# A change to a kernel

A Trainium2 kernel in raw Bass. Each change is traced through the code before it is run; then its result is given, and at the end why.

## The inputs

From the reference program:

~~~python
kernel_name = 'mk_cond_seq_d1_seqx_r2_3b6518'
_drawn_inputs = setup_inputs
def setup_inputs(seed: int=0):
    np.random.seed(seed)
    _w = jnp.asarray
    def _rec_inputs():
        import jax
        import jax.numpy as jnp
        _rk = jax.random.key(seed)
        x = -0.000125 + 0.9999 * jax.random.normal(jax.random.fold_in(_rk, 1), (4, 1024, 1024), jnp.float32)
        _lenS = 1024 - jax.random.randint(jax.random.fold_in(_rk, 7), (4,), 0, max(1, 1024 // 4) + 1, jnp.int32)
        _lenS2 = 1024 - jax.random.randint(jax.random.fold_in(_rk, 8), (4,), 0, max(1, 1024 // 4) + 1, jnp.int32)
        cond_2048 = 0.00782532 + 1.00527 * jax.random.normal(jax.random.fold_in(_rk, 11), (4, 1024), jnp.float32)
        return (x, cond_2048)
    x, cond_2048 = _rec_inputs()
    def _L0_cond_setup():
        import jax, jax.numpy as jnp
        import numpy as np
        B, T, LATENT, FFN, TEMB = (4, 2048, 128, 512, 1024)
        D = 8 * LATENT
        LN_EPS = 1e-05
        def _layernorm(h, g, b):
            mu = jnp.mean(h, axis=-1, keepdims=True)
            var = jnp.mean(jnp.square(h - mu), axis=-1, keepdims=True)
            return (h - mu) * jax.lax.rsqrt(var + LN_EPS) * g + b
        key = jax.random.key(seed)
        ks = jax.random.split(key, 12)
        s1 = 1.0 / np.sqrt(LATENT)
        s2 = 1.0 / np.sqrt(FFN)
        sd = 1.0 / np.sqrt(D)
        st = 1.0 / np.sqrt(TEMB)
        return {'x': jax.random.normal(ks[0], (B, T, D), dtype=jnp.float32), 'emb': jax.random.normal(ks[1], (B, TEMB), dtype=jnp.float32), 'W1': jax.random.uniform(ks[2], (8, LATENT, FFN), jnp.float32, -s1, s1), 'b1': jax.random.uniform(ks[3], (8, FFN), jnp.float32, -s1, s1), 'W2': jax.random.uniform(ks[4], (8, FFN, LATENT), jnp.float32, -s2, s2), 'b2': jax.random.uniform(ks[5], (8, LATENT), jnp.float32, -s2, s2), 'emb_W': jax.random.uniform(ks[6], (TEMB, 2 * D), jnp.float32, -st, st), 'emb_b': jax.random.uniform(ks[7], (2 * D,), jnp.float32, -st, st), 'ln_g': jnp.ones((D,), jnp.float32), 'ln_b': jnp.zeros((D,), jnp.float32), 'out_W': jax.random.uniform(ks[8], (D, D), jnp.float32, -sd, sd), 'out_b': jax.random.uniform(ks[9], (D,), jnp.float32, -sd, sd)}
    _L0_cond_all = _L0_cond_setup()
    _L0_cond_in = {k: v for k, v in _L0_cond_all.items() if k in ('W1', 'b1', 'W2', 'b2', 'emb_W', 'emb_b', 'ln_g', 'ln_b', 'out_W', 'out_b')}
    del _L0_cond_all
    return {'x': x, 'cond_2048': cond_2048, 'L0_cond_W1': _L0_cond_in['W1'], 'L0_cond_b1': _L0_cond_in['b1'], 'L0_cond_W2': _L0_cond_in['W2'], 'L0_cond_b2': _L0_cond_in['b2'], 'L0_cond_emb_W': _L0_cond_in['emb_W'], 'L0_cond_emb_b': _L0_cond_in['emb_b'], 'L0_cond_ln_g': _L0_cond_in['ln_g'], 'L0_cond_ln_b': _L0_cond_in['ln_b'], 'L0_cond_out_W': _L0_cond_in['out_W'], 'L0_cond_out_b': _L0_cond_in['out_b']}
def setup_inputs(seed=0):
    import zlib
    import numpy as np
    out = dict(_drawn_inputs(seed))
    spreads = {'L0_cond_ln_g': (1.0, 0.2), 'L0_cond_ln_b': (0.0, 0.1)}
    factors = {'L0_cond_emb_b': 6.371, 'L0_cond_out_b': 3.407}
    for name, (base, spread) in spreads.items():
        noise = np.random.default_rng([zlib.crc32(name.encode()), seed]).standard_normal(out[name].shape)
        drawn = base * np.exp(spread * noise) if base else spread * noise
        out[name] = jnp.asarray(drawn.astype(out[name].dtype))
    for name, factor in factors.items():
        out[name] = (out[name] * factor).astype(out[name].dtype)
    return out
~~~

## The kernel

This version passes the check below.

~~~python
from contextlib import ExitStack
import concourse.bass as bass
from concourse import mybir
P = 128
F32 = mybir.dt.float32
F32R = mybir.dt.float32r
ALU = mybir.AluOpType
ACT = mybir.ActivationFunctionType
BANK = 512
LN_EPS = 1e-5
def cond_ffn_program(nc, x, cond, W1, b1, W2, b2, emb_W, emb_b, ln_g, ln_b, out_W, out_b, out):
    B, T, D = x.shape
    G, L, FF = W1.shape
    C = FF // P
    KE = cond.shape[1] // P
    NE = emb_W.shape[1] // P
    TA = T
    SUB = TA // P
    NA = B * T // TA
    TB = BANK
    H = TA // TB
    NB = B * T // TB
    SB = TB // P
    K = G * C
    assert L == P and D == G * L and TA == 2 * BANK and D == 2 * BANK and G % 2 == 0 and C == 4
    y_scratch = nc.dram_tensor("y_scratch", [NB, P, G, TB], F32, kind="Internal").ap()
    R_B1 = 0
    R_B2 = R_B1 + G * C
    R_EB = R_B2 + G
    R_G = R_EB + NE
    R_B = R_G + G
    R_C = R_B + G
    ROWS = R_C + B * KE
    assert ROWS <= P
    with ExitStack() as ctx:
        def sb(name, shape, dt=F32, scope=ctx):
            return scope.enter_context(nc.sbuf_tensor(name, shape, dt))
        def sem(name):
            return ctx.enter_context(nc.semaphore(name))
        psum = ctx.enter_context(nc.psum_tensor("psum", [P, 8, BANK], F32))
        oW_hi = sb("oW_hi", [P, G, D], F32R)
        oW_lo = sb("oW_lo", [P, G, D], F32R)
        ident = sb("ident", [P, P])
        cols = sb("cols", [P, ROWS])
        ones_r = sb("ones_r", [P, P], F32R)
        eps = sb("eps", [P, 1])
        stat = sb("stat", [P, TB])
        sum_hi = sb("sum_hi", [P, TB], F32R)
        sum_lo = sb("sum_lo", [P, TB], F32R)
        cond_silu = sb("cond_silu", [P, KE, 32])
        emb_rows = sb("emb_rows", [P, BANK])
        vec_rows = emb_rows[:, 0:P]
        emb = sb("emb", [P, NE, B])
        mod_a = sb("mod_a", [P, B, G])
        mod_c = sb("mod_c", [P, B, G])
        mod_t = sb("mod_t", [P, B, G])
        with ExitStack() as a:
            W = sb("W", [P, G, 4, FF], F32R, a)
            xT_hi = sb("xT_hi", [P, 2, TA], F32R, a)
            xT_lo = sb("xT_lo", [P, 2, TA], F32R, a)
            g_raw = sb("g_raw", [P, 2, TA], F32, a)
            g_hi = sb("g_hi", [P, 2, TA], F32R, a)
            g_lo = sb("g_lo", [P, 2, TA], F32R, a)
            xT_raw = sb("xT_raw", [P, TA], F32, a)
            xin = sb("xin", [P, 2, SUB, P], F32, a)
            y_stage = sb("y_stage", [P, 2, TA], F32, a)
            wraw = sb("wraw", [P, 2, 2 * FF], F32, a)
            assert D == 2 * FF == KE * P
        with ExitStack() as b:
            yb0 = sb("yb0", [P, G, TB], F32, b)
            sq0 = sb("sq0", [P, G, TB], F32, b)
            s_hi0 = sb("s_hi0", [P, G, TB], F32R, b)
            sq = sb("sq", [P, G, TB], F32, b)
            yb1 = sb("yb1", [P, G, TB], F32, b)
            s_hi1 = sb("s_hi1", [P, G, TB], F32R, b)
            s_lo1 = sb("s_lo1", [P, G, TB], F32R, b)
            res = sb("res", [P, 2, D], F32, b)
            out_b_all = sb("out_b_all", [P, D], F32, b)
        with ExitStack() as b:
            sb("below_s_lo0", [P, G, TB], F32, b)
            s_lo0 = sb("s_lo0", [P, G, TB], F32R, b)
        yb = (yb0, yb1)
        s_hi = (s_hi0, s_hi1)
        s_lo = (s_lo0, s_lo1)
        W1_HI, W1_LO, W2_HI, W2_LO = range(4)
        HG = G // 2
        sp_waits = sem("sp_waits")
        ident_zeroed = sem("ident_zeroed")
        ident_ready = sem("ident_ready")
        vec_landed = sem("vec_landed")
        vec_turned = sem("vec_turned")
        cols_ready = sem("cols_ready")
        ones_set = sem("ones_set")
        ones_ready = sem("ones_ready")
        wraw_landed = [sem(f"wraw_landed{s}") for s in range(2)]
        w_hi_done = sem("w_hi_done")
        w_split0 = sem("w_split0")
        aw_hi_done = sem("aw_hi_done")
        pw_split = sem("pw_split")
        silu_cond_done = sem("silu_cond_done")
        cond_zeroed = sem("cond_zeroed")
        emb_landed = sem("emb_landed")
        emb_chunk = sem("emb_chunk")
        emb_copied = sem("emb_copied")
        emb_turned = sem("emb_turned")
        mod_step = sem("mod_step")
        x_landed = [sem(f"x_landed{s}") for s in range(2)]
        xT_psum = sem("xT_psum")
        xraw_done = sem("xraw_done")
        xhi_done = sem("xhi_done")
        xlo_done = sem("xlo_done")
        s1_done = sem("s1_done")
        gelu_done = sem("gelu_done")
        ghi_done = sem("ghi_done")
        glo_done = sem("glo_done")
        s2_done = sem("s2_done")
        y_psum_free = sem("y_psum_free")
        y_staged = sem("y_staged")
        y_stored = [sem(f"y_stored{s}") for s in range(2)]
        y0_landed = sem("y0_landed")
        y0_sum = sem("y0_sum")
        y0_split = sem("y0_split")
        y0_stat = sem("y0_stat")
        y0_mean = sem("y0_mean")
        y0_centred = sem("y0_centred")
        y0_squared = sem("y0_squared")
        y0_var = sem("y0_var")
        y0_std = sem("y0_std")
        y0_rstd = sem("y0_rstd")
        y0_normed = sem("y0_normed")
        y0_silu = sem("y0_silu")
        y0_shi = sem("y0_shi")
        y0_slo = sem("y0_slo")
        y_landed = [sem(f"y_landed{s}") for s in range(2)]
        tree = sem("tree")
        sum_split = sem("sum_split")
        stat_psum = sem("stat_psum")
        centred = sem("centred")
        squared = sem("squared")
        std_done = sem("std_done")
        rstd_done = sem("rstd_done")
        normed = sem("normed")
        silu_done = sem("silu_done")
        shi_done = sem("shi_done")
        slo_done = sem("slo_done")
        proj_done = sem("proj_done")
        out_b_landed = sem("out_b_landed")
        res_landed = [sem(f"res_landed{s}") for s in range(2)]
        res_biased = sem("res_biased")
        out_ready = sem("out_ready")
        out_stored = [sem(f"out_stored{s}") for s in range(2)]
        def ring(s):
            return psum[:, 2 * s:2 * s + 2, :].rearrange("p b n -> p (b n)")
        def y_psum(s):
            return psum[:, 4 + 2 * s:6 + 2 * s, :].rearrange("p b n -> p (b n)")
        proj = [ring(0), ring(1)]
        mean_ps = psum[:, 4]
        var_ps = psum[:, 5]
        K_EMB = list(range(2, K - 2, 3))[:KE]
        K_TURN = K_EMB[-1] + 2
        K_Y0, K_MEAN, K_VAR = 8, 15, 24
        assert len(K_EMB) == KE and NE == 4 * BANK // P
        def ring_plan(last):
            uses = [("S", 0), ("S", 1)]
            for k in range(K):
                if k % C == 0 and not (last and k // C + 1 == G):
                    uses.append(("T", k // C + 1))
                if last and k in K_EMB:
                    uses.append(("E", K_EMB.index(k)))
                if last and k == K_TURN:
                    uses.append(("F", 0))
                if last and k == K_MEAN:
                    uses.append(("M", 0))
                if last and k == K_VAR:
                    uses.append(("V", 0))
                if not (last and k + 2 >= K):
                    uses.append(("S", k + 2))
            slot = {u: (j + 1) % 2 for j, u in enumerate(uses)}
            before = {u: uses[j - 2] for j, u in enumerate(uses) if j >= 2}
            return slot, before
        PLAN = {last: ring_plan(last) for last in (False, True)}
        x_cols = x.rearrange("b (s p) (g l) -> b g p s l", p=P, l=L)
        y_out = y_scratch.rearrange("(i h) p g t -> i g p h t", h=H)
        oW_rows = out_W.rearrange("(g p) n -> g p n", p=P)
        ROWS_PER_BLOCK = G // (NA - 2)
        assert ROWS_PER_BLOCK == 4 and C == 4
        def load_weights(engine, m):
            s = m % 2
            engine.dma_start(wraw[:, s, 0:FF], W1[m]).then_inc(wraw_landed[s], 16)
            engine.dma_start(wraw[:, s, FF:2 * FF].rearrange("p (c l) -> p c l", c=C),
                             W2[m].rearrange("(c p) l -> p c l", p=P)).then_inc(wraw_landed[s], 16)
        x_rows = x.rearrange("b (h s p) d -> (b h) s p d", p=P, s=SB)
        out_rows = out.rearrange("b (h s p) d -> (b h) s p d", p=P, s=SB)
        block = ctx.enter_context(nc.Block())
        @block.sync
        def _(sp):
            def wait(signal, value):
                sp.wait_ge(signal, value)
                sp.sem_inc(sp_waits, 1)
            def load_x(i, g):
                sp.dma_start(xin[:, g % 2], x_cols[i, g]).then_inc(x_landed[g % 2], 16)
            load_x(0, 0)
            for r0, v in ((R_B1, b1.rearrange("g (c p) -> (g c) p", p=P)), (R_B2, b2),
                          (R_EB, emb_b.rearrange("(n p) -> n p", p=P)),
                          (R_G, ln_g.rearrange("(n p) -> n p", p=P)),
                          (R_B, ln_b.rearrange("(n p) -> n p", p=P)),
                          (R_C, cond.rearrange("b (k p) -> (b k) p", p=P))):
                sp.dma_start(vec_rows[r0:r0 + v.shape[0], :], v).then_inc(vec_landed, 16)
            load_x(0, 1)
            def load_emb(r):
                sp.dma_start(wraw[:].rearrange("p s q -> p (s q)"), emb_W[r * P:(r + 1) * P, :]
                             ).then_inc(emb_landed, 16)
            def body(i, start, last):
                if last:
                    wait(pw_split, 2 * (2 * G - 1))
                    load_emb(0)
                for k in range(K):
                    g = k // C
                    if start and k % C == 0 and g + 2 < G:
                        if g == 0:
                            wait(w_split0, 2)
                        else:
                            wait(pw_split, 2 * g)
                        load_weights(sp, g + 2)
                    if not start and not last and k % (2 * C) == 0:
                        r = ROWS_PER_BLOCK * i - ROWS_PER_BLOCK + g // 2
                        wait(pw_split, 2 * (G - 1) - 2 + 2 * r)
                        sp.dma_start(wraw[:, (g // 2) % 2], oW_rows[r]).then_inc(wraw_landed[(g // 2) % 2], 16)
                    if k % C == 0 and not (last and g + 2 >= G):
                        wait(xT_psum, G * i + g + 1)
                        if g + 2 < G:
                            load_x(i, g + 2)
                        else:
                            load_x(i + 1, g + 2 - G)
                    if last and k in K_EMB[:-1]:
                        r = K_EMB.index(k)
                        wait(emb_chunk, r + 1)
                        load_emb(r + 1)
                    if last and k == K_Y0:
                        wait(s2_done, K * i + 2 * C)
                        for s in range(2):
                            wait(y_stored[s], 16 * (G // 2 + 1))
                        sp.dma_start(yb[0][:], y_scratch[0]).then_inc(y0_landed, 16)
                    if last and k == K - 2:
                        wait(s1_done, K * NA)
                        sp.dma_start(yb[1][:], y_scratch[1]).then_inc(y_landed[1], 16)
                    if k % C == C - 1:
                        wait(y_staged, G * i + g + 1)
                        sp.dma_start(y_out[i, g], y_stage[:, g % 2].rearrange("p (h t) -> p h t", h=H)
                                     ).then_inc(y_stored[g % 2], 16)
            body(0, True, False)
            with sp.Fori(1, NA - 1) as i:
                body(i, False, False)
            body(NA - 1, False, True)
            for s in range(2):
                wait(y_stored[s], 16 * (NA * G // 2 + 1))
            def load_res(i, t):
                sp.dma_start(res[:, t % 2], x_rows[i, t]).then_inc(res_landed[t % 2], 16)
            sp.dma_start(out_b_all[:], out_b.rearrange("(o d) -> o d", o=1).to_broadcast([P, D])
                         ).then_inc(out_b_landed, 16)
            load_res(0, 0)
            load_res(0, 1)
            wait(y0_slo, HG)
            sp.dma_start(yb[0][:], y_scratch[2]).then_inc(y_landed[0], 16)
            def window(i, w, load, last):
                for t in range(SB):
                    wait(out_ready, SB * i + t + 1)
                    sp.dma_start(out_rows[i, t], res[:, t % 2]).then_inc(out_stored[t % 2], 16)
                    if not (last and t + 2 >= SB):
                        wait(out_stored[t % 2], 16 * ((SB // 2) * i + t // 2 + 1))
                        load_res(i + (t + 2) // SB, (t + 2) % SB)
                if load:
                    s = (w + 1) % 2
                    wait(slo_done, 2 * i + 2)
                    sp.dma_start(yb[s][:], y_scratch[i + 3]).then_inc(y_landed[s], 16)
            with sp.Fori(0, NB // 2 - 2) as j:
                window(2 * j, 0, True, False)
                window(2 * j + 1, 1, True, False)
            for i in range(NB - 4, NB):
                window(i, i % 2, i + 3 < NB, i == NB - 1)
            for s in range(2):
                wait(out_stored[s], 16 * NB * SB // 2)
        @block.gpsimd
        def _(pool):
            nc.gpsimd.memset(ident[:], 0.0).then_inc(ident_zeroed, 1)
            pool.wait_ge(ident_zeroed, 1)
            nc.gpsimd.affine_select(out=ident[:], in_=ident[:], compare_op=ALU.not_equal, fill=1.0,
                                    base=0, pattern=[[-1, P]], channel_multiplier=1).then_inc(ident_ready, 1)
            def low(hi, lo, raw):
                nc.gpsimd.tensor_tensor(lo, raw, hi.bitcast(F32), ALU.subtract).then_inc(pw_split, 1)
            for m in range(1, G):
                pool.wait_ge(wraw_landed[m % 2], 32 * (m // 2 + 1))
                for j in range(2):
                    pool.wait_ge(aw_hi_done, 2 * (m - 1) + j + 1)
                    low(W[:, m, 2 * j], W[:, m, 2 * j + 1], wraw[:, m % 2, j * FF:(j + 1) * FF])
            with pool.Fori(0, G // 2) as j:
                for s in range(2):
                    pool.wait_ge(aw_hi_done, 2 * (G - 1) + 2 * j + s + 1)
                    for c in (0, FF):
                        low(oW_hi[:, 2 * j + s, c:c + FF], oW_lo[:, 2 * j + s, c:c + FF], wraw[:, s, c:c + FF])
            def split_sum(n):
                nc.gpsimd.tensor_copy(sum_hi[:], stat[:]).then_inc(y0_split, 1)
                pool.wait_ge(y0_split, 2 * n + 1)
                nc.gpsimd.tensor_tensor(sum_lo[:], stat[:], sum_hi[:].bitcast(F32), ALU.subtract
                                        ).then_inc(y0_split, 1)
            pool.wait_ge(y0_landed, 16)
            for g in range(1, G):
                if g > 1:
                    pool.wait_ge(y0_sum, g - 1)
                nc.gpsimd.tensor_tensor(stat[:], yb0[:, 0] if g == 1 else stat[:], yb0[:, g], ALU.add
                                        ).then_inc(y0_sum, 1)
            pool.wait_ge(y0_sum, G - 1)
            split_sum(0)
            pool.wait_ge(y0_mean, 1)
            for g in range(G):
                nc.gpsimd.tensor_tensor(yb0[:, g], yb0[:, g], stat[:], ALU.subtract).then_inc(y0_centred, 1)
            pool.wait_ge(y0_centred, G)
            for g in range(1, G):
                pool.wait_ge(y0_squared, g // 2 + 1)
                if g > 1:
                    pool.wait_ge(y0_sum, G - 1 + g - 1)
                nc.gpsimd.tensor_tensor(stat[:], sq0[:, 0] if g == 1 else stat[:], sq0[:, g], ALU.add
                                        ).then_inc(y0_sum, 1)
            pool.wait_ge(y0_sum, 2 * (G - 1))
            pool.wait_ge(y0_stat, 1)
            split_sum(1)
            pool.wait_ge(y0_rstd, 3)
            for g in range(G):
                nc.gpsimd.tensor_tensor(yb0[:, g], yb0[:, g], stat[:], ALU.mult).then_inc(y0_normed, 1)
            pool.wait_ge(out_b_landed, 16)
            with pool.Fori(0, NB) as i:
                for t in range(SB):
                    pool.wait_ge(res_landed[t % 2], 16 * ((SB // 2) * i + t // 2 + 1))
                    nc.gpsimd.tensor_tensor(res[:, t % 2], res[:, t % 2], out_b_all[:], ALU.add
                                            ).then_inc(res_biased, 1)
        @block.scalar
        def _(act):
            load_weights(act, 0)
            load_weights(act, 1)
            act.sem_inc(y_psum_free, 2)
            for s in range(2):
                act.sem_inc(y_stored[s], 16)
            def copy_xT(n, slot):
                act.wait_ge(xT_psum, n + 1)
                nc.scalar.copy(xT_raw[:], ring(slot)).then_inc(xraw_done, 1)
            def round_xT(n, g):
                act.wait_ge(xraw_done, n + 1)
                nc.scalar.copy(xT_hi[:, g % 2], xT_raw[:]).then_inc(xhi_done, 1)
            def gelu(m, k, slot):
                act.wait_ge(s1_done, m + 1)
                nc.scalar.activation(g_raw[:, k % 2], ring(slot), ACT.Gelu,
                                     bias=cols[:, R_B1 + k:R_B1 + k + 1]).then_inc(gelu_done, 1)
            copy_xT(0, 0)
            round_xT(0, 0)
            act.wait_ge(cols_ready, 1)
            act.wait_ge(cond_zeroed, 1)
            nc.scalar.activation(cond_silu[:, :, 0:B], cols[:, R_C:R_C + B * KE].rearrange("p (b k) -> p k b", b=B),
                                 ACT.Silu).then_inc(silu_cond_done, 1)
            nc.scalar.preload_act_table(ACT.Gelu)
            gelu(0, 0, 1)
            gelu(1, 1, 0)
            def round_group(m):
                act.wait_ge(wraw_landed[m % 2], 32 * (m // 2 + 1))
                for j in range(2):
                    nc.scalar.copy(W[:, m, 2 * j], wraw[:, m % 2, j * FF:(j + 1) * FF]).then_inc(aw_hi_done, 1)
            round_group(1)
            def stage_y(i, g):
                act.wait_ge(s2_done, K * i + C * g + C)
                act.wait_ge(y_stored[g % 2], 16 * ((G // 2) * i + g // 2 + 1))
                nc.scalar.activation(y_stage[:, g % 2], y_psum(g % 2), ACT.Identity,
                                     bias=cols[:, R_B2 + g:R_B2 + g + 1]).then_inc(y_staged, 1)
                act.wait_ge(y_staged, G * i + g + 1)
                act.sem_inc(y_psum_free, 1)
            def body(i, start, last):
                slot, _ = PLAN[last]
                for k in range(K):
                    g = k // C
                    if ("T", g + 1) in slot and k % C == 0:
                        act.wait_ge(xlo_done, G * i + g + 1)
                        copy_xT(G * i + g + 1, slot["T", g + 1])
                        round_xT(G * i + g + 1, (g + 1) % G)
                    if ("S", k + 2) in slot:
                        act.wait_ge(glo_done, K * i + k + 1)
                        gelu(K * i + k + 2, (k + 2) % K, slot["S", k + 2])
                    if last and k == K_MEAN:
                        act.wait_ge(y0_stat, 1)
                        nc.scalar.copy(stat[:], ring(slot["M", 0])[:, 0:TB]).then_inc(y0_mean, 1)
                    if last and K_MEAN + 2 <= k < K_MEAN + 6:
                        j = k - K_MEAN - 2
                        act.wait_ge(y0_centred, 2 * j + 2)
                        if j == 0:
                            act.wait_ge(s2_done, K * i + 4 * C)
                        nc.scalar.activation(sq0[:, 2 * j:2 * j + 2], yb0[:, 2 * j:2 * j + 2], ACT.Square
                                             ).then_inc(y0_squared, 1)
                    if last and k == K_VAR:
                        act.wait_ge(y0_stat, 2)
                        act.wait_ge(y0_centred, G)
                        nc.scalar.copy(stat[:], ring(slot["V", 0])[:, 0:TB]).then_inc(y0_var, 1)
                        act.wait_ge(y0_var, 1)
                        nc.scalar.activation(stat[:], stat[:], ACT.Sqrt, bias=eps[:]).then_inc(y0_std, 1)
                        nc.scalar.preload_act_table(ACT.Gelu)
                    if start and k % C == 1 and g + 2 < G:
                        round_group(g + 2)
                    if not start and not last and k % (2 * C) == C - 1:
                        r = ROWS_PER_BLOCK * i - ROWS_PER_BLOCK + g // 2
                        act.wait_ge(wraw_landed[(g // 2) % 2],
                                    32 * G // 2 + 16 * (ROWS_PER_BLOCK // 2 * i - ROWS_PER_BLOCK // 2 + g // 4 + 1))
                        nc.scalar.copy(oW_hi[:, r], wraw[:, (g // 2) % 2]).then_inc(aw_hi_done, 1)
                    if k % C == C - 1 and not (last and g == G - 1):
                        stage_y(i, g)
            body(0, True, False)
            with act.Fori(1, NA - 1) as i:
                body(i, False, False)
            body(NA - 1, False, True)
            nc.scalar.preload_act_table(ACT.Silu)
            def silu_group(s, b, g):
                return nc.scalar.activation(yb[s][:, g], yb[s][:, g], ACT.Silu,
                                            scale=mod_a[:, b, g:g + 1], bias=mod_c[:, b, g:g + 1])
            act.wait_ge(mod_step, 5)
            for g in range(G):
                if g == HG:
                    stage_y(NA - 1, G - 1)
                act.wait_ge(y0_normed, g + 1)
                silu_group(0, 0, g).then_inc(y0_silu, 1)
            def norm(i, s, b):
                for h in range(2):
                    half = slice(h * HG, (h + 1) * HG)
                    act.wait_ge(centred, 2 * i + h + 1)
                    nc.scalar.activation(sq[:, half], yb[s][:, half], ACT.Square).then_inc(squared, 1)
                nc.scalar.preload_act_table(ACT.Sqrt)
                act.wait_ge(stat_psum, 2 * i + 2)
                nc.scalar.activation(stat[:], var_ps, ACT.Sqrt, bias=eps[:]).then_inc(std_done, 1)
                nc.scalar.preload_act_table(ACT.Silu)
                for g in range(G):
                    if g % HG == 0:
                        act.wait_ge(normed, 2 * i + g // HG + 1)
                    silu_group(s, b, g).then_inc(silu_done, 1)
            with act.Fori(0, NB // 2 - 1) as j:
                norm(2 * j, 1, j)
                norm(2 * j + 1, 0, j + 1)
            norm(NB - 2, 1, NB // 2 - 1)
        @block.vector
        def _(dve):
            nc.vector.memset(stat[:, 0:P], 1.0 / D).then_inc(ones_set, 1)
            nc.vector.memset(eps[:], LN_EPS).then_inc(ones_set, 1)
            nc.vector.memset(cond_silu[:], 0.0).then_inc(cond_zeroed, 1)
            dve.wait_ge(ones_set, 2)
            nc.vector.tensor_copy(ones_r[:], stat[:, 0:P]).then_inc(ones_ready, 1)
            dve.wait_ge(wraw_landed[0], 32)
            for j in range(2):
                raw = wraw[:, 0, j * FF:(j + 1) * FF]
                nc.vector.tensor_copy(W[:, 0, 2 * j], raw).then_inc(w_hi_done, 1)
                dve.wait_ge(w_hi_done, j + 1)
                nc.vector.tensor_tensor(W[:, 0, 2 * j + 1], raw, W[:, 0, 2 * j].bitcast(F32), ALU.subtract
                                        ).then_inc(w_split0, 1)
            dve.wait_ge(vec_turned, 1)
            nc.vector.tensor_copy(cols[:], psum[:, 4, 0:ROWS]).then_inc(cols_ready, 1)
            def rest_xT(n, g):
                dve.wait_ge(xhi_done, n + 1)
                nc.vector.tensor_tensor(xT_lo[:, g % 2], xT_raw[:], xT_hi[:, g % 2].bitcast(F32),
                                        ALU.subtract).then_inc(xlo_done, 1)
            def split_gelu(m, s):
                dve.wait_ge(gelu_done, m + 1)
                nc.vector.tensor_copy(g_hi[:, s], g_raw[:, s]).then_inc(ghi_done, 1)
                dve.wait_ge(ghi_done, m + 1)
                nc.vector.tensor_tensor(g_lo[:, s], g_raw[:, s], g_hi[:, s].bitcast(F32),
                                        ALU.subtract).then_inc(glo_done, 1)
            def modulation():
                dve.wait_ge(emb_copied, KE + 1)
                nc.vector.tensor_tensor(emb[:], emb[:], cols[:, R_EB:R_EB + NE].unsqueeze(2).to_broadcast([P, NE, B]),
                                        ALU.add).then_inc(mod_step, 1)
                dve.wait_ge(mod_step, 1)
                scale = emb[:, 0:G].rearrange("p g b -> p b g")
                shift = emb[:, G:NE].rearrange("p g b -> p b g")
                g_all = cols[:, R_G:R_G + G].unsqueeze(1).to_broadcast([P, B, G])
                b_all = cols[:, R_B:R_B + G].unsqueeze(1).to_broadcast([P, B, G])
                nc.vector.tensor_scalar(mod_t[:], scale, 1.0, None, ALU.add).then_inc(mod_step, 1)
                dve.wait_ge(mod_step, 2)
                nc.vector.tensor_tensor(mod_a[:], mod_t[:], g_all, ALU.mult).then_inc(mod_step, 1)
                nc.vector.tensor_tensor(mod_c[:], mod_t[:], b_all, ALU.mult).then_inc(mod_step, 1)
                dve.wait_ge(mod_step, 4)
                nc.vector.tensor_tensor(mod_c[:], mod_c[:], shift, ALU.add).then_inc(mod_step, 1)
            rest_xT(0, 0)
            split_gelu(0, 0)
            split_gelu(1, 1)
            def body(i, last):
                slot, _ = PLAN[last]
                for k in range(K):
                    g = k // C
                    if last and k in K_EMB:
                        r = K_EMB.index(k)
                        dve.wait_ge(emb_chunk, r + 1)
                        ps = ring(slot["E", r])[:, 0:BANK]
                        if r == 0:
                            nc.vector.tensor_copy(emb_rows[:], ps).then_inc(emb_copied, 1)
                        else:
                            dve.wait_ge(emb_copied, r)
                            nc.vector.tensor_tensor(emb_rows[:], ps, emb_rows[:], ALU.add).then_inc(emb_copied, 1)
                    if last and k == K_TURN:
                        dve.wait_ge(emb_turned, 1)
                        ps = ring(slot["F", 0])[:, 0:BANK].rearrange("p (c j m) -> p j c m", c=4, j=4)
                        nc.vector.tensor_copy(emb[:].rearrange("p (j c) b -> p j c b", j=4), ps[:, :, :, 0:B]
                                              ).then_inc(emb_copied, 1)
                    if ("T", g + 1) in slot and k % C == 0:
                        rest_xT(G * i + g + 1, (g + 1) % G)
                    if ("S", k + 2) in slot:
                        dve.wait_ge(s2_done, K * i + k + 1)
                        split_gelu(K * i + k + 2, k % 2)
                    if last and k in (K_VAR + 1, K_VAR + 2, K_VAR + 3):
                        dve.wait_ge(y0_std, 1)
                        cuts = (0, 160, 336, TB)
                        piece = slice(cuts[k - K_VAR - 1], cuts[k - K_VAR])
                        nc.vector.reciprocal(stat[:, piece], stat[:, piece]).then_inc(y0_rstd, 1)
                    if last and k == K_TURN + 2:
                        modulation()
            with dve.Fori(0, NA - 1) as i:
                body(i, False)
            body(NA - 1, True)
            for h in range(HG):
                two = slice(2 * h, 2 * h + 2)
                dve.wait_ge(y0_silu, 2 * h + 2)
                nc.vector.tensor_copy(s_hi0[:, two], yb0[:, two]).then_inc(y0_shi, 1)
                dve.wait_ge(y0_shi, h + 1)
                nc.vector.tensor_tensor(s_lo0[:, two], yb0[:, two], s_hi0[:, two].bitcast(F32),
                                        ALU.subtract).then_inc(y0_slo, 1)
            def group_sum(n, src):
                nc.vector.tensor_tensor(sq[:, 0:4], src[:, 0:4], src[:, 4:8], ALU.add).then_inc(tree, 1)
                dve.wait_ge(tree, 3 * n + 1)
                nc.vector.tensor_tensor(sq[:, 0:2], sq[:, 0:2], sq[:, 2:4], ALU.add).then_inc(tree, 1)
                dve.wait_ge(tree, 3 * n + 2)
                nc.vector.tensor_tensor(stat[:], sq[:, 0], sq[:, 1], ALU.add).then_inc(tree, 1)
                dve.wait_ge(tree, 3 * n + 3)
                nc.vector.tensor_copy(sum_hi[:], stat[:]).then_inc(sum_split, 1)
                dve.wait_ge(sum_split, 2 * n + 1)
                nc.vector.tensor_tensor(sum_lo[:], stat[:], sum_hi[:].bitcast(F32), ALU.subtract
                                        ).then_inc(sum_split, 1)
            def finish(i, t):
                dve.wait_ge(proj_done, SB * i + t + 1)
                dve.wait_ge(res_biased, SB * i + t + 1)
                nc.vector.tensor_tensor(res[:, t % 2], proj[t % 2], res[:, t % 2], ALU.add
                                        ).then_inc(out_ready, 1)
            def centre(i, s, h):
                half = yb[s][:, h * HG:(h + 1) * HG]
                nc.vector.tensor_tensor(half, half, mean_ps.unsqueeze(1).to_broadcast([P, HG, TB]),
                                        ALU.subtract).then_inc(centred, 1)
            def normalise(i, s, h):
                half = yb[s][:, h * HG:(h + 1) * HG]
                nc.vector.tensor_tensor(half, half, stat[:].unsqueeze(1).to_broadcast([P, HG, TB]),
                                        ALU.mult).then_inc(normed, 1)
            def split_silu(i, s, h):
                half = slice(h * HG, (h + 1) * HG)
                dve.wait_ge(silu_done, G * i + (h + 1) * HG)
                nc.vector.tensor_copy(s_hi[s][:, half], yb[s][:, half]).then_inc(shi_done, 1)
                dve.wait_ge(shi_done, 2 * i + h + 1)
                nc.vector.tensor_tensor(s_lo[s][:, half], yb[s][:, half], s_hi[s][:, half].bitcast(F32),
                                        ALU.subtract).then_inc(slo_done, 1)
            def window(i, s, landed, last):
                if last:
                    for t in range(SB):
                        finish(i, t)
                    return
                dve.wait_ge(y_landed[s], 16 * landed)
                group_sum(2 * i, yb[s])
                dve.wait_ge(stat_psum, 2 * i + 1)
                centre(i, s, 0)
                centre(i, s, 1)
                finish(i, 0)
                dve.wait_ge(squared, 2 * i + 2)
                group_sum(2 * i + 1, sq)
                dve.wait_ge(std_done, i + 1)
                nc.vector.reciprocal(stat[:], stat[:]).then_inc(rstd_done, 1)
                finish(i, 1)
                dve.wait_ge(rstd_done, i + 1)
                normalise(i, s, 0)
                normalise(i, s, 1)
                split_silu(i, s, 0)
                finish(i, 2)
                split_silu(i, s, 1)
                finish(i, 3)
            dve.wait_ge(s2_done, K * NA)
            with dve.Fori(0, NB // 2 - 1) as j:
                window(2 * j, 1, j + 1, False)
                window(2 * j + 1, 0, j + 1, False)
            window(NB - 2, 1, NB // 2, False)
            window(NB - 1, 0, 0, True)
        @block.tensor
        def _(pe):
            def turn_x(slot, g):
                for s in range(SUB):
                    mm = nc.tensor.transpose(ring(slot)[:, s * P:(s + 1) * P], xin[:, g % 2, s], ident[:])
                mm.then_inc(xT_psum, 1)
            def first(k, slot, part=None):
                g, c = k // C, k % C
                cut = slice(c * P, (c + 1) * P)
                for n, (w, v) in enumerate(((W1_HI, xT_hi), (W1_LO, xT_hi), (W1_HI, xT_lo))):
                    if n == 2 and part is not None:
                        pe.wait_ge(xlo_done, part)
                    for h in range(2):
                        mm = nc.tensor.matmul(ring(slot)[:, h * BANK:(h + 1) * BANK], W[:, g, w, cut],
                                              v[:, g % 2, h * BANK:(h + 1) * BANK],
                                              start=(n == 0), stop=(n == 2))
                mm.then_inc(s1_done, 1)
            def second(k):
                g, c = k // C, k % C
                cut = slice(c * P, (c + 1) * P)
                for n, (w, v) in enumerate(((W2_HI, g_hi), (W2_LO, g_hi), (W2_HI, g_lo))):
                    for h in range(2):
                        mm = nc.tensor.matmul(y_psum(g % 2)[:, h * BANK:(h + 1) * BANK], W[:, g, w, cut],
                                              v[:, k % 2, h * BANK:(h + 1) * BANK],
                                              start=(c == 0 and n == 0), stop=(c == C - 1 and n == 2))
                mm.then_inc(s2_done, 1)
            def mean_of_sum(ps):
                nc.tensor.matmul(ps, ones_r[:], sum_hi[:], start=True, stop=False)
                return nc.tensor.matmul(ps, ones_r[:], sum_lo[:], start=False, stop=True)
            def embed(r, ps):
                pe.wait_ge(emb_landed, 16 * (r + 1))
                for j in range(4):
                    mm = nc.tensor.matmul(ps[32 * j:32 * j + 32, 0:BANK], cond_silu[:, r],
                                          wraw[:].rearrange("p s q -> p (s q)")[:, j * BANK:(j + 1) * BANK],
                                          start=True, stop=True, tile_position=(0, 32 * j))
                mm.then_inc(emb_chunk, 1)
            pe.wait_ge(ident_ready, 1)
            pe.wait_ge(x_landed[0], 16)
            turn_x(0, 0)
            pe.wait_ge(vec_landed, 16 * 6)
            nc.tensor.transpose(psum[:, 4, 0:ROWS], vec_rows[0:ROWS, :], ident[0:ROWS, 0:ROWS]
                                ).then_inc(vec_turned, 1)
            pe.wait_ge(w_split0, 2)
            pe.wait_ge(xhi_done, 1)
            first(0, 1, part=1)
            first(1, 0)
            def body(i, start, last):
                slot, before = PLAN[last]
                def take(use):
                    kind, n = before[use]
                    if kind == "S":
                        pe.wait_ge(gelu_done, K * i + n + 1)
                    elif kind == "T":
                        pe.wait_ge(xraw_done, G * i + n + 1)
                    elif kind == "E":
                        pe.wait_ge(emb_copied, n + 1)
                    elif kind == "F":
                        pe.wait_ge(emb_copied, KE + 1)
                    else:
                        pe.wait_ge({"M": y0_mean, "V": y0_var}[kind], 1)
                    return slot[use]
                for k in range(K):
                    g = k // C
                    if k % C == 0 and ("T", g + 1) in slot:
                        if g + 1 < G:
                            pe.wait_ge(x_landed[(g + 1) % 2], 16 * ((G // 2) * i + (g + 1) // 2 + 1))
                        else:
                            pe.wait_ge(x_landed[0], 16 * ((G // 2) * i + G // 2 + 1))
                        turn_x(take(("T", g + 1)), (g + 1) % G)
                    if last and k in K_EMB:
                        r = K_EMB.index(k)
                        embed(r, ring(take(("E", r))))
                    if last and k == K_TURN:
                        ps = ring(take(("F", 0)))
                        pe.wait_ge(emb_copied, KE)
                        for c in range(4):
                            mm = nc.tensor.transpose(ps[:, c * P:(c + 1) * P], emb_rows[:, c * P:(c + 1) * P],
                                                     ident[:])
                        mm.then_inc(emb_turned, 1)
                    if last and k == K_MEAN:
                        s = take(("M", 0))
                        pe.wait_ge(y0_split, 2)
                        mean_of_sum(ring(s)[:, 0:TB]).then_inc(y0_stat, 1)
                    if last and k == K_VAR:
                        s = take(("V", 0))
                        pe.wait_ge(y0_split, 4)
                        mean_of_sum(ring(s)[:, 0:TB]).then_inc(y0_stat, 1)
                    if ("S", k + 2) in slot:
                        s = take(("S", k + 2))
                        if k % C == C - 2:
                            pe.wait_ge(xlo_done, G * i + g + 2)
                            if start and g + 1 < G:
                                pe.wait_ge(pw_split, 2 * (g + 1))
                        first((k + 2) % K, s)
                    pe.wait_ge(glo_done, K * i + k + 1)
                    if k % C == 0:
                        pe.wait_ge(y_psum_free, G * i + g + 1)
                    second(k)
            pe.wait_ge(silu_cond_done, 1)
            pe.wait_ge(ones_ready, 1)
            body(0, True, False)
            with pe.Fori(1, NA - 1) as i:
                body(i, False, False)
            body(NA - 1, False, True)
            def project(s, t, g):
                cut = slice(t * P, (t + 1) * P)
                for n, (v, w) in enumerate(((s_hi[s], oW_hi), (s_hi[s], oW_lo), (s_lo[s], oW_hi))):
                    for h in range(2):
                        mm = nc.tensor.matmul(proj[t % 2][:, h * BANK:(h + 1) * BANK], v[:, g, cut],
                                              w[:, g, h * BANK:(h + 1) * BANK],
                                              start=(g == 0 and n == 0), stop=(g == G - 1 and n == 2))
                if g == G - 1:
                    mm.then_inc(proj_done, 1)
            def window(i, s, first, last):
                at_mean, at_var = ((1, 1), (2, 4)) if first else ((1, 0), (2, 2))
                for t in range(SB):
                    if not (first and t < 2):
                        pe.wait_ge(out_ready, SB * i + t - 1)
                    for g in range(G):
                        if t == 0 and first and g % 2 == 0:
                            pe.wait_ge(y0_slo, g // 2 + 1)
                        if t == 0 and not first and g % HG == 0:
                            pe.wait_ge(slo_done, 2 * i - 2 + g // HG + 1)
                        project(s, t, g)
                        if (t, g) == at_mean and not last:
                            if first:
                                pe.wait_ge(y_psum_free, NA * G + 2)
                            pe.wait_ge(sum_split, 4 * i + 2)
                            mean_of_sum(mean_ps).then_inc(stat_psum, 1)
                        if (t, g) == at_var and not last:
                            pe.wait_ge(sum_split, 4 * i + 4)
                            mean_of_sum(var_ps).then_inc(stat_psum, 1)
            window(0, 0, True, False)
            window(1, 1, False, False)
            with pe.Fori(1, NB // 2 - 1) as j:
                window(2 * j, 0, False, False)
                window(2 * j + 1, 1, False, False)
            window(NB - 2, 0, False, False)
            window(NB - 1, 1, False, True)
_INS = ["x", "cond_2048", "L0_cond_W1", "L0_cond_b1", "L0_cond_W2", "L0_cond_b2", "L0_cond_emb_W",
        "L0_cond_emb_b", "L0_cond_ln_g", "L0_cond_ln_b", "L0_cond_out_W", "L0_cond_out_b"]
def kernel(**inputs):
    import numpy as _np
    import concourse.bacc as _bacc
    from concourse import mybir as _mybir
    from concourse.bass_utils import run_bass_kernel_spmd as _run
    nc = _bacc.Bacc("TRN2", target_bir_lowering=False, num_devices=1)
    arrays, args = {}, []
    for name in _INS:
        a = _np.ascontiguousarray(inputs[name])
        arrays[f"in_{name}"] = a
        args.append(nc.dram_tensor(f"in_{name}", a.shape, _mybir.dt.from_np(a.dtype), kind="ExternalInput").ap())
    args.append(nc.dram_tensor("out", arrays["in_x"].shape, F32, kind="ExternalOutput").ap())
    cond_ffn_program(nc, *args)
    r = _run(nc, [arrays], core_ids=[0])
    return r.results[0]["out"]
~~~

## The check

Each version is built for the chip and then run in the instruction-level simulator with its race detector on. The run must end, and the outputs must be finite and agree with the reference within bounds. A version can fail by a data race, a semaphore race, a deadlock, NaN or inf, wrong values, a read of memory that it has not written, or a refusal by the build. The simulator fills memory that was never written with NaN and refuses most reads of bytes that still belong to an earlier tile.

## Change 1, to the kernel above

~~~diff
--- before.py
+++ after.py
@@ -156,7 +156,7 @@
         proj = [ring(0), ring(1)]
         mean_ps = psum[:, 4]
         var_ps = psum[:, 5]
-        K_EMB = list(range(2, K - 2, 3))[:KE]
+        K_EMB = list(range(6, K - 4, 2))[:KE]
         K_TURN = K_EMB[-1] + 2
         K_Y0, K_MEAN, K_VAR = 8, 15, 24
         assert len(K_EMB) == KE and NE == 4 * BANK // P
~~~

### Trace

1. The diff has one hunk. `K_EMB` changes from `range(2, K - 2, 3)` to `range(6, K - 4, 2)`, cut to `KE`. It moves the `E` uses of the PSUM ring, the `wraw` loads and `emb_rows` additions. `K_TURN = K_EMB[-1] + 2` moves the `F` use and `modulation()`.

2. Values: K = 32, KE = 8. The new range has 11 members, and the first eight are 6, 8, 10, 12, 14, 16, 18, 20. `len(K_EMB) == KE` holds. K_TURN goes from 25 to 22, and modulation from k = 27 to 24. K_MEAN = 15 and K_VAR = 24 stay.

3. Does the ring still join the previous body? The non-last plan is unchanged: S32 has j = 40, slot 1, and S33 has slot 0. They match S0 and S1 of the last body, so the entry is consistent.

4. Do the engines issue in plan order? The plan appends T, E, F, M, V, S, and PE's body tests them in that order. For k = 6 to 8 the uses are E0, S8, S9, T3, E1, S10. E0 follows S6 in its slot (`gelu_done`), S8 follows S7, S9 follows E0 (`emb_copied` 1), T3 follows S8, E1 follows S9, S10 follows T3 (`xraw_done`). Each reuse waits for its reader.

5. Can the first group deadlock? PE at k = 8 needs gelu 9 for E1. ACT issues it at k = 7, after `glo_done` for index 7, which DVE splits at k = 5 after `s2_done` for k = 5. DVE copies E0 at k = 6, before PE's S9 at k = 7 needs it. These all point backwards.

6. Can SP block a load? `load_emb(0)` precedes the loop. SP at k = 6 waits `emb_chunk` 1, then loads chunk 1, used by PE at k = 8. SP at k = 8 loads x group 4, waits `emb_chunk` 2, loads chunk 2, then handles K_Y0. PE's T3 at k = 8 needs x group 3, issued by SP at k = 4. At k = 12, PE needs x group 4 and chunk 3, issued at k = 8 and k = 10. At k = 18 SP issues chunk 7 for PE at k = 20. No load waits on its own user.

7. Is `wraw` overwritten while read? `load_emb(r + 1)` waits `emb_chunk` r + 1, on the last of four matmuls. The Trainium skill's TensorE page says matmuls complete in program order, so all four have read their rows. The first load waits `pw_split` 30, after the output-weight splits. Layout: region a places `wraw` at 124–132 KiB, while region b ends at 124 KiB. The yb0 load cannot touch it.

8. Mean: k = 14 gives E4, S16; k = 15 gives M, S17. M follows E4 and waits `emb_copied` 5, which DVE produces at its k = 14. T5 at k = 16 follows M and waits `y0_mean`; ACT does this at k = 15 after gelu 17. Pool needs only yb0, requested by SP at k = 8. Closed.

9. End of embedding: k = 20 gives T6, E7, S22; k = 21, S23; k = 22, F, S24; k = 23, S25. F follows S22 and also waits `emb_copied` 8, reached at DVE k = 20. DVE's F copy waits `emb_turned`; S25 waits `emb_copied` 9. At k = 22 PE also waits `xlo_done` for group 6, done by DVE at k = 20 after E7. DVE is not stuck there, since E7 was issued by PE at k = 20.

10. Variance and modulation now share k = 24. T7 follows S24, V follows S25, S26 follows T7, and S27 follows V through `y0_var`. DVE runs the T7 rest, split 26, then modulation, whose waits are `emb_copied` 9 and its own `mod_step`. It writes only emb, mod_t, mod_a, mod_c. The reciprocals at k = 25 to 27 touch only `stat`. Both DVE writers of `emb` are separated by the wait. Does V depend on modulation? No: V needs Pool's `y0_split` 4 and ACT's squares at k = 17 to 20.

11. Is any sum changed? `emb_rows` still gets chunks 0 to 7 in the same order with `dve.wait_ge(emb_copied, r)`, and ACT's `mod_step` 5 wait precedes the SiLU that reads mod_a. The projection's first ring write waits `y0_slo`, which follows SiLU and every gelu on ACT; E and F were drained by DVE earlier.

12. The riskiest new access is the F transpose at k = 22 in the slot S22 used, closed by `gelu_done` through `take` and by `pe.wait_ge(emb_copied, KE)`. No race, cycle or changed value appears, so the forecast is a pass.

Verdict before the run: it passes the check (chance of passing: 94 in 100).

### Result

The version passed the check.

## Why change 1 passed

A near version deadlocked:

~~~text
DeadlockException: Deadlock detected!
simulate(): machine quiescent with 48 timeline(s) still parked — deadlock:
  core 0 I-1586: parked on SemWait { wait: SyncWait { sync_type: semaphore, id: 120, ant_name: Some("mod_step"), wait_mode: sem_ge_imm, wait_value: Some(5), wait_reg: None }, receive_overhead_ns: 4 }
  core 0 I-2307: parked on SemWait { wait: SyncWait { sync_type: semaphore, id: 147, ant_name: Some("y0_silu"), wait_mode: sem_ge_imm, wait_value: Some(2), wait_reg: None }, receive_overhead_ns: 7 }
[cut]
~~~

From that version to this one:

~~~diff
--- before.py
+++ after.py
@@ -157,5 +157,5 @@
         mean_ps = psum[:, 4]
         var_ps = psum[:, 5]
-        K_EMB = list(range(7, K - 2, 3))[:KE]
+        K_EMB = list(range(6, K - 4, 2))[:KE]
         K_TURN = K_EMB[-1] + 2
         K_Y0, K_MEAN, K_VAR = 8, 15, 24
~~~

The place that could most easily break is the guard `if last and k == K_TURN + 2: modulation()` inside `for k in range(K)`, with K = 32. In this version `K_EMB = list(range(6, K - 4, 2))[:KE]` ends at 20. `K_TURN = K_EMB[-1] + 2` is then 22, so modulation is emitted at k = 24 and supplies all five `mod_step` increments.

The near version's `range(7, K - 2, 3)` gives 7, 10, 13, 16, 19, 22, 25, 28. It also has eight entries, so `assert len(K_EMB) == KE` accepts it. K_TURN becomes 30 and modulation needs k = 32, which the loop never reaches. No `mod_step` increment is emitted.

The message fits this. I-1586 is parked on `mod_step` with wait value 5, which is `act.wait_ge(mod_step, 5)` ahead of the SiLU loop. I-2307 waits for `y0_silu` 2, which only that loop can supply.

The rule comes from the code: the step selected by the guard must lie inside the unrolled range. The moved ring uses also hold, because `take` waits for each slot's previous reader.

The trace in hindsight. Steps 2 and 10 decide it by placing modulation at k = 24 and following its waits, and step 11 names the consumer, `mod_step` 5. None of them states the bound 24 < 32 as the condition that lets the block exist, and step 12 names the F transpose as the riskiest place instead. The recounts agree: index 40 for S32, K_TURN 22, F after S22, V after S25, and `wraw` at 124 to 132 KiB. The pass settles for the simulator the doubts about cycles, ring reuse and values in steps 4 to 11. It settles nothing about the chip.

To carry over. When a change moves a list of unrolled step indices, compute every index derived from its last entry and check that each guarded block still falls inside the loop. An assert on the list's length does not check that.
